# Gated quantised cross-product and causal attention block over four batches

A Trainium2 kernel in raw Bass, and a series of changes to it. Each change is traced through the code, then its result is given.

The kernel runs four batches: a prologue handles the first batch's front end, then `per_batch` runs a register-indexed loop of two passes and two unrolled passes, each working on batch `b` and, but for the last, preparing batch `b + 1`. GpSimd turns layernorm statistics into scales and shifts and does the scaling up and magic-number rounding of context and activation tiles in `tile_buf`. ScalarE applies layernorms, exponentials and the high halves of split operands. VectorE finds maxima and scales and forms most low halves, while TensorE transposes and multiplies through PSUM banks. Explicit semaphores with counts that grow by a fixed amount per batch order everything, and the `Chain` helper orders dependent instructions on one engine.

## The inputs

The reference program's inputs, by name, type and shape:

~~~text
x: float32 [4, 512, 512]
ctx_2048: float32 [4, 512, 512]
g_xattn: float32 [1]
g_ffn: float32 [1]
L0_ffn_Wa: float32 [512, 1536]
L0_ffn_Wp: float32 [512, 512]
L0_ffn_w_std: float32 [16]
L0_ffn_w_rec: float32 [16]
~~~

## The kernel

This version passes the check below. Parts that the changes do not touch are left out, as marked.

~~~python
import concourse.bass as bass
from concourse import mybir
from concourse.alu_op_type import AluOpType as ALU
from contextlib import ExitStack
FP32 = mybir.dt.float32
FP32R = mybir.dt.float32r
BF16 = mybir.dt.bfloat16
U16 = mybir.dt.uint16
U32 = mybir.dt.uint32
ACT = mybir.ActivationFunctionType
AX = mybir.AxisListType
B, T, C = 4, 512, 512
H, D, R = 16, 32, 8
DS = D - R
P = 128
PV_ROWS = 64 + D + 1
NT = T // P
NK = C // P
NF = 3 * C
STEPS = H // 2
SLOTS = 4
SCALE = float(D) ** -0.5
FP8_MAX, ACT_EPS, W_EPS, LN_EPS = 448.0, 1e-4, 1e-6, 1e-5
MAGIC, MIN_NORMAL, EXPONENT_BITS = 1.5 * 2.0 ** 20, 2.0 ** -6, 0x7F80
MAX_UNITS = [[(3, 0)], [(2, 0), (0, 384)], [(1, 0)]]
EXP_UNITS = [[(0, 0)], [(1, 0), (3, 384)], [(2, 0)]]
PROB_COL = [0, 512, 1024, 896]
UNIT_COL = [0, 512, 1024]
UNIT_LEN = [512, 512, 256]
FILL = [
    ["Q2", "W0", "", "W1"],
    ["K2", "W2", "", "W3"],
    ["Q3", "", "", ""],
    ["K3", "X0", "", "X1"],
    ["S0", "X2", "S1", "X3"],
    ["S2", "H0", "H1", "S3"],
    ["", "H2", "H3", "A0"],
    ["q0", "A1", "k0", "q1 k1"],
]
LAST_FILL = [
    ["Q2", "", "", "K2"],
    ["Q3", "", "", ""],
    ["K3", "", "", "Y0"],
    ["Y1", "", "", ""],
    ["Y2", "", "", "Y3"],
    ["Y4", "", "", ""],
    ["Y5", "", "", "Y6"],
    ["", "", "", "Y7"],
]
DOWN = {(0, 0): [0], (0, 2): [1], (1, 0): [2], (1, 2): [3],
        (3, 0): [4], (3, 2): [5], (4, 0): [6], (4, 2): [7]}
LN1 = {(1, 0): [0], (1, 1): [1], (1, 3): [2], (2, 0): [3]}
LN2 = {(5, 0): [0, 1], (6, 0): [2, 3]}
DVE_CHAIN, POOL_CHAIN = 40, 13
def pieces(u, gap, more, ctx_more):
    for name in (FILL if more else LAST_FILL)[u][gap].split():
        if name[0] != "A" or ctx_more:
            yield name[0], int(name[1])
class Chain:
    def __init__(self, eng, sem):
        self.eng, self.sem, self.base, self.n = eng, sem, 0, 0
    def __call__(self, ins, wait=lambda eng, sem, count: eng.wait_ge(sem, count)):
        self.n += 1
        ins.then_inc(self.sem, 1)
        wait(self.eng, self.sem, self.base + self.n)
    def at(self, base):
        self.base, self.n = base, 0
def flamingo_block(nc, x, ctx, g_xattn, g_ffn, wa, wp, w_std, w_rec, out):
    es = ExitStack()
    with es:
        def sb(name, shape, dt=FP32):
            return es.enter_context(nc.sbuf_tensor(name, shape, dt))
        def pb(name, dt=FP32):
            return es.enter_context(nc.psum_tensor(name, [P, 512], dt))
        def sem(name):
            return es.enter_context(nc.semaphore(name))
        w_hi, w_lo = sb("w_hi", [P, NK, NF], FP32R), sb("w_lo", [P, NK, NF], FP32R)
        wp_hi, wp_lo = sb("wp_hi", [P, NK, C], FP32R), sb("wp_lo", [P, NK, C], FP32R)
# ... lines 79 to 85 left out
        ctx_raw = sb("ctx_raw", [P, NT, C])
        tile_buf = sb("tile_buf", [P, 4, C])
        v_aug = sb("v_aug", [P, NT, H, D + 1])
        work = sb("work", [P, 4608])
# ... lines 90 to 92 left out
        def magic(n, k):
            if isinstance(n, int) and n == 0:
                place = (values if k < NT else x_all[:, 1, 2, :])[:, 256 * (k % 2):256 * (k % 2) + 256]
            else:
                place = ctx_raw[:, k % NT, 0:256]
            return place.bitcast(BF16)
# ... lines 99 to 124 left out
        rstd1, rstd2 = sb("rstd1", [P, NT]), sb("rstd2", [P, NT])
        shift1, shift2 = sb("shift1", [P, NT]), sb("shift2", [P, NT])
        row_max = sb("row_max", [P, 2, 8])
        neg_max = sb("neg_max", [8, P], FP32R)
# ... lines 129 to 140 left out
        s_tanh = sem("s_tanh")
        s_root = sem("s_root")
        s_diag, s_spread = sem("s_diag"), sem("s_spread")
        s_wload = [sem(f"s_wload{i}") for i in range(NK + 1)]
        s_wscaled = sem("s_wscaled")
        s_whi = sem("s_whi")
        s_wlo = sem("s_wlo")
        s_wvlo = sem("s_wvlo")
        s_xround = sem("s_xround")
        s_xup = sem("s_xup")
        s_xload = [sem(f"s_xload{i}") for i in range(NT)]
        s_ctxload = [sem(f"s_ctxload{i}") for i in range(NT)]
        s_amax = sem("s_amax")
        s_amaxt = sem("s_amaxt")
        s_top = sem("s_top")
        s_topt = sem("s_topt")
        s_wscale = sem("s_wscale")
        s_var1, s_rstd1 = sem("s_var1"), sem("s_rstd1")
        s_rstd2 = sem("s_rstd2")
        s_xscale = sem("s_xscale")
        s_scaled = sem("s_scaled")
        s_magic = sem("s_magic")
        s_round = sem("s_round")
        s_quant = sem("s_quant")
        s_xc, s_xn = sem("s_xc"), sem("s_xn")
        s_hn = sem("s_hn")
        s_turn = sem("s_turn")
        s_thi, s_tlo = sem("s_thi"), sem("s_tlo")
        s_cross, s_x1 = sem("s_cross"), sem("s_x1")
        s_qk, s_qkhi, s_qklo = sem("s_qk"), sem("s_qkhi"), sem("s_qklo")
        s_v, s_vcopy = sem("s_v"), sem("s_vcopy")
        s_stack = [sem(f"s_stack{i}") for i in range(SLOTS)]
        s_negrow = [sem(f"s_negrow{i}") for i in range(SLOTS)]
        s_sm, s_max = sem("s_sm"), sem("s_max")
        s_mt, s_neg = sem("s_mt"), sem("s_neg")
        s_st, s_exp = sem("s_st"), sem("s_exp")
        s_causal = sem("s_causal")
        s_pv = sem("s_pv")
        s_pvcopy, s_pvt = sem("s_pvcopy"), sem("s_pvt")
        s_norm = sem("s_norm")
        s_yt, s_yhi, s_ylo = sem("s_yt"), sem("s_yhi"), sem("s_ylo")
        s_wpmm = sem("s_wpmm")
        s_outt = sem("s_outt")
        s_store = sem("s_store")
        s_dve = sem("s_dve")
        s_pool = sem("s_pool")
        FIRST_OUT = NT
        def wait_apart(eng, sem, count):
            if not isinstance(count, int):
                count = eng.to_reg(count)
                eng.wait_ge(s_begun, 1)
            eng.wait_ge(sem, count)
        def per_batch(eng, body):
            with eng.Fori(0, B - 2) as b:
                body(b, True, True)
            body(B - 2, True, False)
            body(B - 1, False, False)
        def x_tile(n, i):
            return x_all[:, n % 2, i, :] if isinstance(n, int) else x_all[:, bass.ds(n % 2, 1), i, :]
        def like_x(ap, n):
            return ap if isinstance(n, int) else ap.unsqueeze(1)
        def late_output(b):
            return isinstance(b, int) and b == B - 2
        FIRST_TURNS = [(name[0], int(name[1])) for name in "W0 X0 W1 W2 W3 X1 X2 X3 H0 H1 H2 H3".split()]
        def first_bank(p):
            return (turn_bank, exp_bank[0])[p % 2]
        block = es.enter_context(nc.Block())
        @block.sync
        def _(sp):
# ... lines 210 to 212 left out
            def load_tiles(n, parity):
                for i in range(NT):
                    sp.dma_start(x_all[:, parity, i, :], x_v[n, i, :, :]).then_inc(s_xload[i], 16)
            def load_ctx(n):
                for i in range(NT):
                    if isinstance(n, int):
                        src, dst = ctx_v[n, i, :, :], ctx_raw[:, i, :]
                    else:
                        src = ctx_v[bass.ds(n, 1), i, :, :].rearrange("a p c -> p a c")
                        dst = ctx_raw[:, i:i + 1, :]
                    sp.dma_start(dst, src).then_inc(s_ctxload[i], 16)
            def stack(n, u, first=False):
                g, s = u // 2, u % SLOTS
                if not first:
# ... lines 227 to 237 left out
            for k in range(NK):
                sp.dma_start(raw_w[k], wa_v[:, k, :]).then_inc(s_wload[k], 16)
            sp.wait_ge(s_scaled, NT)
            load_ctx(1)
            sp.wait_ge(s_wvlo, NK)
# ... lines 243 to 271 left out
                if not late_output(b):
                    wait_apart(sp, s_store, 16 * NT * b + 16 * NT)
            with sp.Fori(0, B - 2) as b:
                body(b, True, True)
            body(B - 2, True, False)
            body(B - 1, False, False)
        @block.gpsimd
        def _(pool):
            chain = Chain(pool, s_pool)
            pool.memset(neg_half[:], -0.5).then_inc(s_begun, 1)
            chain(pool.memset(ident[:], 0.0))
            chain(pool.affine_select(out=ident[:], in_=ident[:], compare_op=ALU.not_equal, fill=1.0,
                                     base=0, pattern=[[-1, P]], channel_multiplier=1))
            pool.wait_ge(s_pool, 2)
            pool.memset(causal[:, 0:T - P], 0.0).then_inc(s_const, 1)
            chain(pool.memset(causal[:, T - P:T], 0.0))
            pool.affine_select(out=causal[:, T - P:T], in_=causal[:, T - P:T], compare_op=ALU.is_ge, fill=-3.0e38,
                               base=0, pattern=[[-1, P]], channel_multiplier=1).then_inc(s_const, 1)
            pool.wait_ge(s_const, 2)
            pool.memset(k_stack[96:97, :, :, :].bitcast(FP32), 1.0).then_inc(s_const, 1)
            pool.wait_ge(s_const, 3)
            pool.memset(v_aug[:, :, :, D:D + 1], 1.0)
            pool.memset(half, 0.5)
            chain(pool.memset(ones, 1.0))
            def inv_std(n, mv, rstd, shift, lo, hi, var_sem, count):
                wait_apart(pool, var_sem, count)
                pool.tensor_scalar(shift[:, lo:hi], mv[:, lo:hi, 0], -1.0, None, ALU.mult)
                chain(pool.tensor_scalar(rstd[:, lo:hi], mv[:, lo:hi, 1], LN_EPS, None, ALU.add))
                return pool.tensor_tensor(rstd[:, lo:hi], rstd[:, lo:hi], neg_half[:, lo:hi], ALU.pow)
            def inv_std1(n):
                inv_std(n, mv1, rstd1, shift1, 0, NT, s_var1, n + 1).then_inc(s_rstd1, 1)
            def inv_std2(n, pair):
                lo, hi = 2 * pair, 2 * pair + 2
                chain(inv_std(n, mv2, rstd2, shift2, lo, hi, s_x1, NT * n + 2 * pair + 2))
                pool.tensor_tensor(shift2[:, lo:hi], shift2[:, lo:hi], rstd2[:, lo:hi], ALU.mult).then_inc(s_rstd2, 1)
            def blocks(ap):
                return ap.rearrange("p (k c) -> p k c", k=NK)
            def spread(scales):
                return scales.unsqueeze(2).broadcast_to([P, NK, P])
            def scale_up(n, k):
                buf = tile_buf[:, k % 4, :]
                if k < NT:
                    if k == 0:
                        pool.wait_ge(s_wscale, n + 1)
                    if not (isinstance(n, int) and n == 0):
                        pool.wait_ge(s_turn, 12 * n - 3 + k)
                    src, up = ctx_raw[:, k, :], w_up[:, NK * k:NK * k + NK]
                else:
                    pool.wait_ge(s_xscale, NT * n + k - NT + 1)
                    src, up = buf, x_up[:, k - NT, :]
                pool.tensor_tensor(blocks(buf), blocks(src), spread(up), ALU.mult).then_inc(s_scaled, 1)
            def quantise(n, k):
                buf = tile_buf[:, k % 4, :]
                pool.wait_ge(s_magic, 8 * n + k + 1)
                chain(pool.tensor_tensor(buf, buf, magic(n, k), ALU.add))
                pool.tensor_tensor(buf, buf, magic(n, k), ALU.subtract).then_inc(s_round, 1)
            def zero_future(b, u, j):
                wait_apart(pool, s_exp, 48 * b + 6 * u + 3 * j + 3)
                three = prob[j].rearrange("p (a c) -> p a c", c=256)[:, 0:5:2, 0:P]
# ... lines 331 to 337 left out
            def weight_lo(k):
                raw, tail = raw_w[k], tails[k]
                v0 = 2 * H * DS
                pool.wait_ge(s_whi, k + 1)
                hi = w_hi[:, k, :].bitcast(FP32)
                qk = w_lo[:, k, 0:2 * C].rearrange("p (h e) -> p h e", e=D)
                qk_h = hi[:, 0:2 * C].rearrange("p (h e) -> p h e", e=D)
                pool.tensor_tensor(qk[:, :, 0:DS], raw[:, 0:v0].rearrange("p (h e) -> p h e", e=DS),
                                   qk_h[:, :, 0:DS], ALU.subtract)
                pool.tensor_tensor(qk[:, :, DS:D], tail.rearrange("p q h e -> p (q h) e"),
                                   qk_h[:, :, DS:D], ALU.subtract).then_inc(s_wlo, 1)
            def weight_lo_v(k):
                v0 = 2 * H * DS
                pool.tensor_tensor(w_lo[:, k, 2 * C:NF], raw_w[k][:, v0:v0 + C],
                                   w_hi[:, k, 2 * C:NF].bitcast(FP32), ALU.subtract).then_inc(s_wvlo, 1)
            def first_round(i):
                buf = first_x[:, i, :]
                pool.wait_ge(s_magic, NT + i)
                chain(pool.tensor_tensor(buf, buf, magic(0, NT + i), ALU.add))
                pool.tensor_tensor(buf, buf, magic(0, NT + i), ALU.subtract).then_inc(s_round, 1)
            inv_std1(0)
            pool.wait_ge(s_small, 96)
            chain(pool.tensor_scalar(root_col[:], root_col[:], 1e-8, None, ALU.max))
            pool.tensor_tensor(root_col[:], root_col[:], half, ALU.pow).then_inc(s_root, 1)
            scale_up(0, 0)
            scale_up(0, 1)
            for k in range(NT):
                quantise(0, k)
                if k + 2 < NT:
                    scale_up(0, k + 2)
            first_round(1)
            first_round(2)
            first_round(3)
            weight_lo(0)
            weight_lo(1)
            inv_std2(0, 0)
            weight_lo(2)
            inv_std2(0, 1)
            weight_lo(3)
            for k in (3, 0, 1, 2):
                weight_lo_v(k)
            pool.sem_inc(s_scaled, NT)
            pool.sem_inc(s_round, 1)
            scale_up(1, 0)
            scale_up(1, 1)
            quantise(1, 0)
            scale_up(1, 2)
            quantise(1, 1)
            scale_up(1, 3)
            quantise(1, 2)
            quantise(1, 3)
            pool.wait_ge(s_whi, NK + 1)
            pool.tensor_tensor(wp_lo[:], raw_wp, wp_hi[:].bitcast(FP32), ALU.subtract).then_inc(s_wvlo, 1)
            first = chain.n
            def body(b, more, ctx_more):
                n = b + 1
                if more:
                    chain.at(first + POOL_CHAIN * b)
                mid = {2: [(scale_up, n, 5)],
                       3: [(quantise, n, 5), (scale_up, n, 7)]}
                after = {0: [(inv_std1, n)],
                         1: [(scale_up, n, 4)],
                         2: [(quantise, n, 4), (scale_up, n, 6)],
                         3: [(quantise, n, 6), (quantise, n, 7)],
                         4: [(inv_std2, n, 0)],
                         5: [(inv_std2, n, 1)]}
# ... lines 404 to 414 left out
                if ctx_more:
                    assert chain.n == POOL_CHAIN, ("POOL_CHAIN", chain.n)
            per_batch(pool, body)
        @block.tensor
        def _(pe):
            def split_product(dst, l_hi, l_lo, r_hi, r_lo, done):
                for k in range(NK):
                    pe.matmul(dst, l_hi(k), r_hi(k), start=(k == 0), stop=False)
                    pe.matmul(dst, l_hi(k), r_lo(k), start=False, stop=False)
                    last = pe.matmul(dst, l_lo(k), r_hi(k), start=False, stop=(k == NK - 1))
                last.then_inc(done, 1)
            def turn(src, done, bank=turn_bank):
                for k in range(NK):
                    last = pe.transpose(bank[:, P * k:P * k + P], src[:, P * k:P * k + P], ident[:])
                last.then_inc(done, 1)
            def ctx_turn(i, n):
                if i == 0:
                    if not (isinstance(n, int) and n == 0):
                        pe.wait_ge(s_tlo, 12 * n)
                    wait_apart(pe, s_amax, n + 1)
                    pe.transpose(turn_bank[0:NT * NK, 0:P], w_amax[:], ident[:]).then_inc(s_amaxt, 1)
                else:
                    wait_apart(pe, s_top, n + 1)
                    pe.transpose(turn_bank[:, 0:NT * NK], w_top_row, ident[0:NT * NK, 0:NT * NK]).then_inc(s_topt, 1)
            def rows_of(t, i):
                return lambda k: t[:, k, P * i:P * i + P]
            def cols_of(t, lo, n):
                return lambda k: t[:, k, lo:lo + n]
            def side(kind, i, n, more, first=False):
                if kind in "WX":
                    k = i + (NT if kind == "X" else 0)
# ... lines 446 to 449 left out
                elif kind == "H":
                    pe.wait_ge(s_hn, NT * n + i + 1)
                    pe.wait_ge(s_tlo, 12 * n + 8 + i)
                    turn(tile_buf[:, i % 4, :], s_turn)
                elif kind == "A":
                    ctx_turn(i, n + 1)
                elif kind == "S":
                    if i >= 2:
                        pe.wait_ge(s_x1, NT * n + i - 1)
                    elif not first:
                        pe.wait_ge(s_qklo, 8 * n - 1 + i)
# ... lines 461 to 470 left out
                else:
                    w, g = (0 if kind in "qQ" else 1), i
                    if g == 0:
                        pe.wait_ge(s_x1, NT * n + 3 + w)
                    elif g == 2:
                        pe.wait_ge(s_vcopy, NT * n + 3 + w)
# ... lines 477 to 484 left out
                    split_product(mm_bank[w][:], cols_of(w_hi, at, P), cols_of(w_lo, at, P),
                                  cols_of(xt_hi, 0, T), cols_of(xt_lo, 0, T), s_qk)
            def scores_for_max(n, u, j, k, first=False):
                s, unit = u % SLOTS, 3 * j + k
                if unit == 0:
# ... lines 490 to 498 left out
            def transpose_max(n, u):
                pe.wait_ge(s_max, 48 * n + 6 * u + 6)
                pe.transpose(turned_max, row_max[:, u % 2, :], ident[:]).then_inc(s_mt, 1)
# ... lines 502 to 524 left out
            def turn_values(b, u):
                pe.wait_ge(s_pvcopy, 8 * b + u + 1)
                for i in range(NT):
                    last = pe.transpose(pv_bank[:, P * i:P * i + PV_ROWS], values[0:PV_ROWS, P * i:P * i + P],
                                        ident[0:PV_ROWS, 0:PV_ROWS])
                last.then_inc(s_pvt, 1)
            def turn_y(b, i):
                if i == 0:
                    pe.wait_ge(s_norm, 8 * b + 8)
                if i == 3:
                    pe.wait_ge(s_ylo, NT * b + 2)
                turn(y[:, i, :], s_yt, y_bank[i])
# ... lines 537 to 548 left out
            def out_product(b, i, more):
                if i < 2 and more:
                    pe.wait_ge(s_vcopy, NT * b + NT + 3 + i)
                else:
                    pe.wait_ge(s_outt, FIRST_OUT + NT * b + i - 1)
                out_half(b, 2 * i)
                out_half(b, 2 * i + 1)
            def late_half(half):
                b, i = B - 2, half // 2
                if half % 2 == 0 and i < 2:
                    pe.wait_ge(s_qklo, 8 * (B - 1) + 7 + i)
                elif half % 2 == 0:
                    pe.wait_ge(s_outt, FIRST_OUT + NT * b + i - 1)
                out_half(b, half)
# ... lines 563 to 566 left out
            pe.wait_ge(s_diag, 1)
            pe.matmul(exp_bank[1][:, 0:2 * H], ones, root_diag, start=True, stop=True).then_inc(s_spread, 1)
            for p, (kind, i) in enumerate(FIRST_TURNS):
                if kind in "WX":
                    pe.wait_ge(s_quant, p + 1)
                else:
                    pe.wait_ge(s_hn, i + 1)
                if p >= 2:
                    pe.wait_ge(s_tlo, p - 1)
# ... lines 576 to 599 left out
            def body(b, more, ctx_more):
                def fill(u, gap):
                    for kind, i in pieces(u, gap, more, ctx_more):
                        if kind == "Y":
                            late_half(i)
                        else:
                            side(kind, i, b if kind in "VQK" else b + 1, more)
                def max_pair(n, u, pair):
                    for unit in (2 * pair, 2 * pair + 1):
                        scores_for_max(n, u, unit // 3, unit % 3)
                def exp_pair(u, pair):
                    for unit in (2 * pair, 2 * pair + 1):
                        scores_t(b, u, unit // 3, unit % 3)
# ... lines 613 to 656 left out
                    for i in range(NT):
                        out_product(b, i, more)
            per_batch(pe, body)
        @block.scalar
        def _(act):
            act.dma_start(gates[:, 0:1], g_xattn.partition_broadcast(P)).then_inc(s_small, 16)
            act.dma_start(gates[:, 1:2], g_ffn.partition_broadcast(P)).then_inc(s_small, 16)
            act.dma_start(wsr[:, 0, :], w_std.partition_broadcast(P)).then_inc(s_small, 16)
            act.dma_start(wsr[:, 1, :], w_rec.partition_broadcast(P)).then_inc(s_small, 16)
            act.dma_start(root_col[0:H, :], w_std.rearrange("(h o) -> h o", o=1)).then_inc(s_small, 16)
            act.dma_start(root_col[H:2 * H, :], w_rec.rearrange("(h o) -> h o", o=1)).then_inc(s_small, 16)
            act.wait_ge(s_small, 96)
            act.activation(gates[:], gates[:], ACT.Tanh).then_inc(s_tanh, 1)
            def turned_hi(k, n):
                act.wait_ge(s_turn, 12 * n + k + 1)
                dst = (wt_hi if k < NT else xt_hi)[:, :, P * (k % 4):P * (k % 4) + P]
                act.activation(dst, turn_bank[:].rearrange("p (k c) -> p k c", k=NK), ACT.Copy).then_inc(s_thi, 1)
            def scale_down(n, k):
                act.wait_ge(s_round, 8 * n + k + 1)
                for j in range(NK):
                    down = w_down[:, NK * k + j:NK * k + j + 1] if k < NT else x_down[:, k - NT, j:j + 1]
                    part = tile_buf[:, k % 4, P * j:P * j + P]
                    last = act.activation(part, part, ACT.Copy, scale=down)
                last.then_inc(s_quant, 1)
            def layernorm_x(n, i, first=False):
                if i == 0:
                    wait_apart(act, s_rstd1, n + 1)
                if not first:
                    wait_apart(act, s_turn, 12 * n + i + 1)
                buf = first_x[:, i, :] if first else tile_buf[:, i, :]
                act.activation(like_x(buf, n), x_tile(n, i), ACT.Identity, bias=shift1[:, i:i + 1]).then_inc(s_xc, 1)
                act.wait_ge(s_xc, NT * n + i + 1)
                act.activation(buf, buf, ACT.Copy, scale=rstd1[:, i:i + 1]).then_inc(s_xn, 1)
            def layernorm_x1(n, i):
                if i % 2 == 0:
                    wait_apart(act, s_rstd2, 2 * n + i // 2 + 1)
                wait_apart(act, s_turn, 12 * n + NT + i + 1)
                act.activation(like_x(tile_buf[:, i, :], n), x_tile(n, i), ACT.Identity,
                               bias=shift2[:, i:i + 1], scale=rstd2[:, i:i + 1]).then_inc(s_hn, 1)
            def first_scale_up(i):
                act.wait_ge(s_xscale, i)
                for j in range(NK):
                    part = first_x[:, i, P * j:P * j + P]
                    last = act.activation(part, part, ACT.Copy, scale=x_up[:, i, j:j + 1])
                last.then_inc(s_xup, 1)
            def qk_split_hi(w, g, n, first=False):
                if not first and w == 0:
                    for s in (2 * g % SLOTS, 2 * g % SLOTS + 1):
                        act.wait_ge(s_stack[s], 192 * (2 * n + g // 2))
                act.wait_ge(s_qk, 8 * n + 2 * g + w + 1)
                act.activation(qk_hi[:, g % 2, w, :], mm_bank[w][:], ACT.Copy).then_inc(s_qkhi, 1)
            def side(kind, i, n):
                if kind in "WXH":
                    turned_hi("WXH".index(kind) * NT + i, n)
                elif kind == "V":
                    act.wait_ge(s_v, NT * n + i + 1)
                    act.activation(v_aug[:, i, :, 0:D], mm_bank[i % 2][:].rearrange("p (h d) -> p h d", h=H),
                                   ACT.Copy).then_inc(s_vcopy, 1)
                elif kind in "qkQK":
                    qk_split_hi(0 if kind in "qQ" else 1, i, n)
            def negate_max(n, u):
                s = u % SLOTS
                act.wait_ge(s_mt, 8 * n + u + 1)
                act.activation(neg_max[:], turned_max, ACT.Copy, scale=-1.0).then_inc(s_neg, 1)
                act.wait_ge(s_neg, 8 * n + u + 1)
                act.dma_start(q_stack[96:97, s, :, :].rearrange("p j (i t) -> p (j i) t", i=NT).bitcast(FP32),
                              neg_max[:].bitcast(FP32)).then_inc(s_negrow[s], 16)
            def copy_values(b, u):
                act.wait_ge(s_pv, 8 * b + u + 1)
                act.activation(values[0:PV_ROWS, :], pv_bank[0:PV_ROWS, :], ACT.Copy).then_inc(s_pvcopy, 1)
            def exponentials(b, u, j, k):
                act.wait_ge(s_st, 48 * b + 6 * u + 3 * j + k + 1)
                act.activation(prob[j][:, UNIT_COL[k]:UNIT_COL[k] + UNIT_LEN[k]],
                               exp_bank[(3 * j + k) % 2][:, 0:UNIT_LEN[k]], ACT.Exp, scale=SCALE).then_inc(s_exp, 1)
            def first_hi(p):
                kind, i = FIRST_TURNS[p]
                act.wait_ge(s_turn, p + 1)
                act.activation((wt_hi if kind == "W" else xt_hi)[:, :, P * i:P * i + P],
                               first_bank(p)[:].rearrange("p (k c) -> p k c", k=NK), ACT.Copy).then_inc(s_thi, 1)
            def first_down(p):
                kind, i = FIRST_TURNS[p]
# ... lines 738 to 748 left out
            def weight_hi(k):
# ... lines 750 to 755 left out
                act.activation(w_hi[:, k, 2 * C:NF], raw[:, 2 * H * DS:2 * H * DS + C],
                               ACT.Copy).then_inc(s_whi, 1)
            for i in range(NT):
                layernorm_x(0, i, first=True)
# ... lines 760 to 778 left out
            act.wait_ge(s_wload[NK], 16)
            act.activation(wp_hi[:], raw_wp, ACT.Copy).then_inc(s_whi, 1)
            for i in range(3):
                side("V", i, 0)
# ... lines 783 to 785 left out
            def body(b, more, ctx_more):
                def fill(u, gap):
                    for kind, i in pieces(u, gap, more, ctx_more):
                        if kind not in "YA":
                            side(kind, i, b if kind in "VQK" else b + 1)
                def down(u, gap):
                    for k in DOWN.get((u, gap), []) if more else []:
                        scale_down(b + 1, k)
                def exp_pair(u, pair):
                    for unit in (2 * pair, 2 * pair + 1):
                        exponentials(b, u, unit // 3, unit % 3)
                def y_hi(i):
                    act.wait_ge(s_yt, NT * b + i + 1)
                    act.activation(wt_hi[:, :, P * i:P * i + P], y_bank[i][:].rearrange("p (k c) -> p k c", k=NK),
                                   ACT.Copy).then_inc(s_yhi, 1)
                def evacuate(u, gap):
                    fill(u, gap)
                    if more:
                        for i in LN1.get((u, gap), []):
                            layernorm_x(b + 1, i)
                        for i in LN2.get((u, gap), []):
                            layernorm_x1(b + 1, i)
                    down(u, gap)
# ... lines 809 to 831 left out
        def _(dve):
            chain = Chain(dve, s_dve)
            def ctx_maximum(n, i):
                dve.wait_ge(s_ctxload[i], 16 * n + 16)
                last = dve.tensor_reduce(w_amax[:, NK * i:NK * i + NK],
                                         ctx_raw[:, i, :].rearrange("p (k c) -> p k c", k=NK),
                                         AX.X, ALU.max, apply_absolute_value=True)
                if i == NT - 1:
                    last.then_inc(s_amax, 1)
            def scales(amax, up, down, eps):
                chain(dve.tensor_scalar(down, amax, eps, None, ALU.max))
                chain(dve.reciprocal(up, down))
                dve.tensor_scalar(up, up, FP8_MAX, None, ALU.mult)
                return dve.tensor_scalar(down, down, 1.0 / FP8_MAX, None, ALU.mult)
            def ctx_top(n):
                dve.wait_ge(s_amaxt, n + 1)
                chain(dve.tensor_reduce(w_top, turn_bank[0:NT * NK, 0:P], AX.X, ALU.max))
                dve.tensor_copy(w_top_row, w_top.broadcast_to([NT * NK, P])).then_inc(s_top, 1)
            def ctx_scales(n):
                dve.wait_ge(s_topt, n + 1)
                scales(turn_bank[:, 0:NT * NK], w_up[:], w_down[:], W_EPS).then_inc(s_wscale, 1)
            def x_stat(n, i):
                wait_apart(dve, s_xload[i], 16 * n + 16)
                last = dve.bn_stats(bn1[:, i, :], x_tile(n, i))
                if i == NT - 1:
                    chain(last, wait_apart)
                    for t in range(NT):
                        last = dve.bn_aggr(mv1[:, t, :], bn1[:, t, :])
                    last.then_inc(s_var1, 1)
            def x_scales(n, i, first=False):
                buf = first_x[:, i, :] if first else tile_buf[:, i, :]
                dve.wait_ge(s_xn, NT * n + i + 1)
                chain(dve.tensor_reduce(x_amax[:, i, :], buf.rearrange("p (k c) -> p k c", k=NK),
                                        AX.X, ALU.max, apply_absolute_value=True))
                last = scales(x_amax[:, i, :], x_up[:, i, :], x_down[:, i, :], ACT_EPS)
                if first and i == 0:
                    chain(last)
                else:
                    last.then_inc(s_xscale, 1)
            def rounding(n, k):
                dve.wait_ge(s_scaled, 8 * n + k + 1)
                m = magic(n, k)
                chain(dve.tensor_scalar(m.bitcast(U16), tile_buf[:, k % 4, :].bitcast(U16)[:, 1::2],
                                        EXPONENT_BITS, None, ALU.bitwise_and))
                dve.tensor_scalar(m, m, MIN_NORMAL, MAGIC, ALU.max, ALU.mult).then_inc(s_magic, 1)
            def turned_lo(k, n):
                dve.wait_ge(s_thi, 12 * n + k + 1)
                hi, lo = (wt_hi, wt_lo) if k < NT else (xt_hi, xt_lo)
                cols = slice(P * (k % 4), P * (k % 4) + P)
                dve.tensor_tensor(lo[:, :, cols], turn_bank[:].rearrange("p (k c) -> p k c", k=NK),
                                  hi[:, :, cols].bitcast(FP32), ALU.subtract).then_inc(s_tlo, 1)
            def residual(n, i):
                dve.wait_ge(s_cross, NT * n + i + 1)
                chain(dve.scalar_tensor_tensor(x_tile(n, i), like_x(mm_bank[i % 2][:], n), gates[:, 0:1],
                                               x_tile(n, i), ALU.mult, ALU.add), wait_apart)
                chain(dve.bn_stats(bn2[:, i, :], x_tile(n, i)), wait_apart)
                dve.bn_aggr(mv2[:, i, :], bn2[:, i, :]).then_inc(s_x1, 1)
            def qk_split_lo(w, g, n):
                dve.wait_ge(s_qkhi, 8 * n + 2 * g + w + 1)
                dve.tensor_tensor(qk_lo[:, g % 2, w, :], mm_bank[w][:], qk_hi[:, g % 2, w, :].bitcast(FP32),
                                  ALU.subtract).then_inc(s_qklo, 1)
            def side(kind, i, n):
                if kind in "WXH":
                    turned_lo("WXH".index(kind) * NT + i, n)
                elif kind == "S":
                    residual(n, i)
                elif kind in "qkQK":
                    qk_split_lo(0 if kind in "qQ" else 1, i, n)
# ... lines 900 to 908 left out
            def normalise(b, u):
                dve.wait_ge(s_pvt, 8 * b + u + 1)
                pv = pv_bank[:].rearrange("p (i j e) -> p j i e", j=2, i=NT)
                rd = rden[:].rearrange("p (j i) -> p j i", j=2)
                chain(dve.reciprocal(rd, pv[:, :, :, D]))
                dve.tensor_tensor(y[:, :, 2 * D * u:2 * D * u + 2 * D].rearrange("p i (j d) -> p j i d", j=2),
                                  pv[:, :, :, 0:D], rd.unsqueeze(3).broadcast_to([P, 2, NT, D]),
                                  ALU.mult).then_inc(s_norm, 1)
            def first_magic(i):
                if i:
                    dve.wait_ge(s_xup, i)
                if i == 3:
                    dve.wait_ge(s_round, NT + 1)
                m = magic(0, NT + i)
                chain(dve.tensor_scalar(m.bitcast(U16), first_x[:, i, :].bitcast(U16)[:, 1::2],
                                        EXPONENT_BITS, None, ALU.bitwise_and))
                return dve.tensor_scalar(m, m, MIN_NORMAL, MAGIC, ALU.max, ALU.mult)
            def first_rounding(i):
                buf = first_x[:, i, :]
                blocks = buf.rearrange("p (k c) -> p k c", k=NK)
                chain(dve.tensor_tensor(blocks, blocks, x_up[:, i, :].unsqueeze(2).broadcast_to([P, NK, P]), ALU.mult))
                chain(first_magic(i))
                chain(dve.tensor_tensor(buf, buf, magic(0, NT + i), ALU.add))
                dve.tensor_tensor(buf, buf, magic(0, NT + i), ALU.subtract).then_inc(s_xround, 1)
            def first_lo(p):
                kind, i = FIRST_TURNS[p]
                dve.wait_ge(s_thi, p + 1)
                hi, lo = (wt_hi, wt_lo) if kind == "W" else (xt_hi, xt_lo)
                cols = slice(P * i, P * i + P)
                dve.tensor_tensor(lo[:, :, cols], first_bank(p)[:].rearrange("p (k c) -> p k c", k=NK),
                                  hi[:, :, cols].bitcast(FP32), ALU.subtract).then_inc(s_tlo, 1)
            def weight_chunk(k):
                raw, tail = raw_w[k], tails[k]
# ... lines 942 to 945 left out
                for q in range(2):
                    dve.tensor_tensor(std[:, q], std[:, q],
                                      wsr_root[:, 0, :].unsqueeze(2).broadcast_to([P, H, DS]), ALU.mult)
                    last = dve.tensor_tensor(low[:, q], low[:, q],
                                             wsr_root[:, 1, :].unsqueeze(2).broadcast_to([P, H, R]), ALU.mult)
                chain(last)
                chain(dve.tensor_copy(tail, low))
                dve.copy_predicated(tail[:, 0], swap, low[:, 1])
                dve.copy_predicated(tail[:, 1], swap, low[:, 0]).then_inc(s_wscaled, 1)
            dve.memset(pv_bank[:], 0.0).then_inc(s_cleared, 1)
            for i in range(NT):
                x_stat(0, i)
            for i in range(NT):
                ctx_maximum(0, i)
            ctx_top(0)
            x_scales(0, 0, first=True)
            ctx_scales(0)
            dve.wait_ge(s_root, 1)
            dve.wait_ge(s_const, 1)
            dve.tensor_scalar(root_diag, ident[0:2 * H, 0:2 * H], root_col[:, 0:1], None,
                              ALU.mult).then_inc(s_diag, 1)
            x_scales(0, 1, first=True)
            x_scales(0, 2, first=True)
            x_scales(0, 3, first=True)
            rounding(0, 0)
            rounding(0, 1)
            first_rounding(0)
            rounding(0, 2)
            rounding(0, 3)
            first_lo(0)
            first_lo(1)
            first_lo(2)
            first_magic(1).then_inc(s_magic, 1)
            first_lo(3)
            first_magic(2).then_inc(s_magic, 1)
            first_lo(4)
            chain(dve.tensor_scalar(swap, wsr[:, 1, :].unsqueeze(2).broadcast_to([P, H, R]), 0.1, None,
                                    ALU.is_gt))
            dve.wait_ge(s_spread, 1)
            chain(dve.tensor_copy(wsr_root[:].rearrange("p q h -> p (q h)"), exp_bank[1][:, 0:2 * H]))
            first_magic(3).then_inc(s_magic, 1)
            first_lo(5)
            weight_chunk(0)
            weight_chunk(1)
            weight_chunk(2)
            first_lo(6)
            dve.wait_ge(s_tanh, 1)
            residual(0, 0)
            first_lo(7)
            residual(0, 1)
            weight_chunk(3)
            residual(0, 2)
            residual(0, 3)
            for i in range(NT):
                ctx_maximum(1, i)
            first_lo(8)
            first_lo(9)
            first_lo(10)
            first_lo(11)
            dve.sem_inc(s_magic, 1)
            dve.sem_inc(s_xscale, 1)
            qk_split_lo(0, 0, 0)
            ctx_top(1)
# ... lines 1009 to 1040 left out
            def body(b, more, ctx_more):
# ... lines 1042 to 1044 left out
                def fill(u, gap):
                    for kind, i in pieces(u, gap, more, ctx_more):
                        if kind == "A":
                            (ctx_scales if i else ctx_top)(n + 1)
                        elif kind != "Y":
                            side(kind, i, b if kind in "VQK" else n)
                        elif i % 2:
                            output(B - 2, i // 2)
                def output(b, i):
                    dve.wait_ge(s_wpmm, NT * b + i + 1)
                    dve.scalar_tensor_tensor(x_tile(b, i), like_x(mm_bank[i % 2][:], b), gates[:, 1:2],
                                             x_tile(b, i), ALU.mult, ALU.add).then_inc(s_outt, 1)
                def beside(u, gap):
                    for f, k in own.get((u, gap), []) if more else []:
                        f(n, k)
                    for f, k in own_ctx.get((u, gap), []) if ctx_more else []:
                        f(n + 1, k)
                def max_pair(n, u, pair):
                    for unit in (2 * pair, 2 * pair + 1):
                        maxima(n, u, unit // 3, unit % 3)
# ... lines 1065 to 1082 left out
                def y_lo(i):
                    dve.wait_ge(s_yhi, NT * b + i + 1)
                    dve.tensor_tensor(wt_lo[:, :, P * i:P * i + P], y_bank[i][:].rearrange("p (k c) -> p k c", k=NK),
                                      wt_hi[:, :, P * i:P * i + P].bitcast(FP32), ALU.subtract).then_inc(s_ylo, 1)
# ... lines 1087 to 1102 left out
_INS = ["x", "ctx_2048", "g_xattn", "g_ffn", "L0_ffn_Wa", "L0_ffn_Wp", "L0_ffn_w_std", "L0_ffn_w_rec"]
def kernel(**inputs):
# ... lines 1105 to 1109 left out
    for name in _INS:
        a = np.ascontiguousarray(inputs[name])
        arrays[f"in_{name}"] = a
        args.append(nc.dram_tensor(f"in_{name}", a.shape, mybir.dt.from_np(a.dtype), kind="ExternalInput").ap())
    out = nc.dram_tensor("out", (B, T, C), FP32, kind="ExternalOutput").ap()
# ... lines 1115 to 1118 left out
~~~

## The check

Each version is built for the chip and then run in the instruction-level simulator with its race detector on. The run must end, and the outputs must be finite and agree with the reference within bounds. A version can fail by a data race (a PSUM bank conflict among them), a semaphore race, a deadlock, NaN or inf, wrong values, a read of memory that it has not written, or a refusal by the build. The simulator fills memory that was never written with NaN and refuses most reads of bytes that still belong to an earlier tile.

## Change 1, to the kernel above

~~~diff
--- before.py
+++ after.py
@@ -974,9 +974,11 @@
             rounding(0, 3)
             first_lo(0)
             first_lo(1)
+            x_scales(0, 2, first=True)
             first_lo(2)
             first_magic(1).then_inc(s_magic, 1)
             first_lo(3)
+            x_scales(0, 3, first=True)
             first_magic(2).then_inc(s_magic, 1)
             first_lo(4)
             chain(dve.tensor_scalar(swap, wsr[:, 1, :].unsqueeze(2).broadcast_to([P, H, R]), 0.1, None,
~~~

The change adds second calls of `x_scales` for tiles 2 and 3 of the first batch, among the `first_lo` steps on the Vector engine, and leaves the earlier calls in place. Two things are to be checked: whether `first_x` still holds unscaled rows, untouched by `first_scale_up`, whenever `x_scales` reads it, and whether every count of `s_xscale` still matches the scales its waiters expect.

`first_scale_up(i)` waits for `s_xscale` at `i` and then rewrites `first_x[:, i, :]` in place. The kept calls for tiles 1, 2 and 3 raise that count to 1, 2 and 3. The added calls wait for `s_xn` at 3 and 4, counts the kept calls have already met, so that wait does not keep the rows unscaled. Scaled rows have block maxima of about 448, which would turn `x_up` and `x_down` into about one. Such wrong values would show when outputs are compared.

`x_scales(0, 0, first=True)` ends in `chain(last)`, so the three kept calls give 3, the two added ones 5, and `dve.sem_inc(s_xscale, 1)` gives 6 in place of 4. `scale_up(1, 4)` waits for 4 + 4 - 4 + 1 = 5, which was the increment of `x_scales(1, 0)` and is now met in the prologue.

GpSimd therefore reads `x_up[:, 0, :]` in `spread(up)` with no order against VectorE's `dve.tensor_scalar(up, up, FP8_MAX, None, ALU.mult)` for batch 1. The race detector stops at this unordered pair, before any comparison.

Verdict: it fails with a data race.

Result: the version failed with a data race.

~~~text
RaceCondition: Single-core race (core 0)
READ(x_up) without proper synchronization with prior op WRITE(x_up) which is DVE instruction #204, but this READ is only synchronized with DVE instructions through #199.
Prior Instruction I-5165 : DVE TensorScalarPtr wait:S[s_dve]>=R[DVE_tmp_5162] out=[dt.float32@x_up_set:[[16, 128], [1, 4]]] in=[dt.float32@x_up_set:[[16, 128], [1, 4]], 448] op0=AluOpType.mult reverse0=False op1=AluOpType.bypass reverse1=False apply_transpose=False is_tensor_scalar_addr=False is_scalar_tensor_tensor=False is_tensor_tensor_scan=False negate_second_output=False 
[cut]
~~~

## Change 2, to the kernel above

This one passes the check and is taken as given; a later change starts from it.

~~~diff
--- before.py
+++ after.py
@@ -51,7 +51,7 @@
         (3, 0): [4], (3, 2): [5], (4, 0): [6], (4, 2): [7]}
 LN1 = {(1, 0): [0], (1, 1): [1], (1, 3): [2], (2, 0): [3]}
 LN2 = {(5, 0): [0, 1], (6, 0): [2, 3]}
-DVE_CHAIN, POOL_CHAIN = 40, 13
+DVE_CHAIN, POOL_CHAIN = 40, 14
 def pieces(u, gap, more, ctx_more):
     for name in (FILL if more else LAST_FILL)[u][gap].split():
         if name[0] != "A" or ctx_more:
@@ -162,7 +162,7 @@
         s_magic = sem("s_magic")
         s_round = sem("s_round")
         s_quant = sem("s_quant")
-        s_xc, s_xn = sem("s_xc"), sem("s_xn")
+        s_xn = sem("s_xn")
         s_hn = sem("s_hn")
         s_turn = sem("s_turn")
         s_thi, s_tlo = sem("s_thi"), sem("s_tlo")
@@ -293,17 +293,16 @@
             pool.memset(v_aug[:, :, :, D:D + 1], 1.0)
             pool.memset(half, 0.5)
             chain(pool.memset(ones, 1.0))
-            def inv_std(n, mv, rstd, shift, lo, hi, var_sem, count):
+            def inv_std(n, mv, rstd, shift, lo, hi, var_sem, rstd_sem, count):
                 wait_apart(pool, var_sem, count)
                 pool.tensor_scalar(shift[:, lo:hi], mv[:, lo:hi, 0], -1.0, None, ALU.mult)
                 chain(pool.tensor_scalar(rstd[:, lo:hi], mv[:, lo:hi, 1], LN_EPS, None, ALU.add))
-                return pool.tensor_tensor(rstd[:, lo:hi], rstd[:, lo:hi], neg_half[:, lo:hi], ALU.pow)
+                chain(pool.tensor_tensor(rstd[:, lo:hi], rstd[:, lo:hi], neg_half[:, lo:hi], ALU.pow))
+                pool.tensor_tensor(shift[:, lo:hi], shift[:, lo:hi], rstd[:, lo:hi], ALU.mult).then_inc(rstd_sem, 1)
             def inv_std1(n):
-                inv_std(n, mv1, rstd1, shift1, 0, NT, s_var1, n + 1).then_inc(s_rstd1, 1)
+                inv_std(n, mv1, rstd1, shift1, 0, NT, s_var1, s_rstd1, n + 1)
             def inv_std2(n, pair):
-                lo, hi = 2 * pair, 2 * pair + 2
-                chain(inv_std(n, mv2, rstd2, shift2, lo, hi, s_x1, NT * n + 2 * pair + 2))
-                pool.tensor_tensor(shift2[:, lo:hi], shift2[:, lo:hi], rstd2[:, lo:hi], ALU.mult).then_inc(s_rstd2, 1)
+                inv_std(n, mv2, rstd2, shift2, 2 * pair, 2 * pair + 2, s_x1, s_rstd2, NT * n + 2 * pair + 2)
             def blocks(ap):
                 return ap.rearrange("p (k c) -> p k c", k=NK)
             def spread(scales):
@@ -678,21 +677,21 @@
                     part = tile_buf[:, k % 4, P * j:P * j + P]
                     last = act.activation(part, part, ACT.Copy, scale=down)
                 last.then_inc(s_quant, 1)
+            def layernorm(n, i, rstd, shift, first=False):
+                buf = first_x[:, i, :] if first else tile_buf[:, i, :]
+                return act.activation(like_x(buf, n), x_tile(n, i), ACT.Identity,
+                                      bias=shift[:, i:i + 1], scale=rstd[:, i:i + 1])
             def layernorm_x(n, i, first=False):
                 if i == 0:
-                    wait_apart(act, s_rstd1, n + 1)
+                    act.wait_ge(s_rstd1, n + 1)
                 if not first:
-                    wait_apart(act, s_turn, 12 * n + i + 1)
-                buf = first_x[:, i, :] if first else tile_buf[:, i, :]
-                act.activation(like_x(buf, n), x_tile(n, i), ACT.Identity, bias=shift1[:, i:i + 1]).then_inc(s_xc, 1)
-                act.wait_ge(s_xc, NT * n + i + 1)
-                act.activation(buf, buf, ACT.Copy, scale=rstd1[:, i:i + 1]).then_inc(s_xn, 1)
+                    act.wait_ge(s_turn, 12 * n + i + 1)
+                layernorm(n, i, rstd1, shift1, first).then_inc(s_xn, 1)
             def layernorm_x1(n, i):
                 if i % 2 == 0:
-                    wait_apart(act, s_rstd2, 2 * n + i // 2 + 1)
-                wait_apart(act, s_turn, 12 * n + NT + i + 1)
-                act.activation(like_x(tile_buf[:, i, :], n), x_tile(n, i), ACT.Identity,
-                               bias=shift2[:, i:i + 1], scale=rstd2[:, i:i + 1]).then_inc(s_hn, 1)
+                    act.wait_ge(s_rstd2, 2 * n + i // 2 + 1)
+                act.wait_ge(s_turn, 12 * n + NT + i + 1)
+                layernorm(n, i, rstd2, shift2).then_inc(s_hn, 1)
             def first_scale_up(i):
                 act.wait_ge(s_xscale, i)
                 for j in range(NK):
~~~

## Change 3, on top of change 2

This one passes the check and is taken as given; a later change starts from it.

~~~diff
--- before.py
+++ after.py
@@ -685,12 +685,12 @@
                 if i == 0:
                     act.wait_ge(s_rstd1, n + 1)
                 if not first:
-                    act.wait_ge(s_turn, 12 * n + i + 1)
+                    wait_apart(act, s_turn, 12 * n + i + 1)
                 layernorm(n, i, rstd1, shift1, first).then_inc(s_xn, 1)
             def layernorm_x1(n, i):
                 if i % 2 == 0:
                     act.wait_ge(s_rstd2, 2 * n + i // 2 + 1)
-                act.wait_ge(s_turn, 12 * n + NT + i + 1)
+                wait_apart(act, s_turn, 12 * n + NT + i + 1)
                 layernorm(n, i, rstd2, shift2).then_inc(s_hn, 1)
             def first_scale_up(i):
                 act.wait_ge(s_xscale, i)
~~~

## Change 4, on top of change 3

~~~diff
--- before.py
+++ after.py
@@ -683,13 +683,13 @@
                                       bias=shift[:, i:i + 1], scale=rstd[:, i:i + 1])
             def layernorm_x(n, i, first=False):
                 if i == 0:
-                    act.wait_ge(s_rstd1, n + 1)
+                    wait_apart(act, s_rstd1, n + 1)
                 if not first:
                     wait_apart(act, s_turn, 12 * n + i + 1)
                 layernorm(n, i, rstd1, shift1, first).then_inc(s_xn, 1)
             def layernorm_x1(n, i):
                 if i % 2 == 0:
-                    act.wait_ge(s_rstd2, 2 * n + i // 2 + 1)
+                    wait_apart(act, s_rstd2, 2 * n + i // 2 + 1)
                 wait_apart(act, s_turn, 12 * n + NT + i + 1)
                 layernorm(n, i, rstd2, shift2).then_inc(s_hn, 1)
             def first_scale_up(i):
~~~

The change puts `wait_apart` back for the `s_rstd1` and `s_rstd2` waits, so every wait in the two layernorm functions uses it while the single fused activation stays. Two things are to be checked: whether each register-indexed activation in `layernorm` is left with operands and waits the build accepts, and whether `s_rstd1` rises only after `shift1` holds its product with `rstd1`.

`layernorm` passes an `x_tile` indexed by `bass.ds(n % 2, 1)`, a `[P, 1]` bias and a `[P, 1]` scale, the operands that `layernorm_x1` has in the kernel above. There, too, both of its waits go through `wait_apart`, so `layernorm_x` and `layernorm_x1` now emit that same accepted sequence. For the integer `n` of the prologue `wait_apart` is one `wait_ge`. The `s_begun` wait is met from GpSimd's first memset on, and the counts `n + 1`, `2 * n + i // 2 + 1` and those of `s_turn` are untouched.

In `inv_std` GpSimd writes `shift` as minus mean, adds `LN_EPS` into `rstd` under `chain`, raises it to minus one half under `chain`, and then multiplies `shift` by `rstd`. Only that product carries `.then_inc(rstd_sem, 1)`. The Trainium skill's page "GPSIMD Engine Reference" has each core serve its own 16 partitions and an instruction complete once all cores' writes have landed. The two `s_pool` waits order the power before the product, the first write of `shift` stands ahead of both on the same cores, as in the `inv_std2` of the kernel above, and the increment follows the product, so `s_rstd1` at `n + 1` covers the finished `shift1`.

Verdict: it passes the check.

Result: the version passed the check.

## Change 5, to the kernel above

~~~diff
--- before.py
+++ after.py
@@ -376,7 +376,6 @@
             weight_lo(3)
             for k in (3, 0, 1, 2):
                 weight_lo_v(k)
-            pool.sem_inc(s_scaled, NT)
             pool.sem_inc(s_round, 1)
             scale_up(1, 0)
             scale_up(1, 1)
~~~

The change removes the GpSimd instruction that adds `NT` to `s_scaled` between the first batch's work and `scale_up(1, 0)`. Two things are to be checked: whether `s_scaled` can still reach the `8 * n + k + 1` that `rounding` waits for from the second batch on, and whether `quantise`, waiting on `s_magic`, and the `scale_up` calls behind it can still proceed.

In the first batch `scale_up(0, 0)` to `scale_up(0, 3)` raise `s_scaled` to 4; the four activation tiles go through `first_x` without raising it. The removed line supplied the other 4, so that batch 1 began at 8. Now `scale_up(1, 0)` and `scale_up(1, 1)` bring the count to 5 and 6, while VectorE's `rounding(1, 0)` waits for `8 * n + k + 1` = 9.

After those two calls GpSimd reaches `quantise(1, 0)`, which waits for `s_magic` at 9. `rounding(0, k)` gives 4, `first_magic` 3 and `dve.sem_inc(s_magic, 1)` 1, so `s_magic` stands at 8, and the ninth increment is the last instruction of `rounding(1, 0)`. The `scale_up` calls that would lift `s_scaled` from 6 to 9 all stand behind `quantise(1, 0)`.

The circle is closed: VectorE needs three more from GpSimd, and GpSimd needs one from VectorE. The Trainium skill's page "PSUM — Partial Sum Buffer" calls the VectorE queue strict FIFO, so later `qk_split_lo` calls never raise `s_qklo`, and TensorE starves behind VectorE. The kernel deadlocks.

Verdict: it deadlocks.

Result: the version deadlocked.

~~~text
DeadlockException: Deadlock detected!
simulate(): machine quiescent with 56 timeline(s) still parked — deadlock:
  core 0 I-100: parked on SemWait { wait: SyncWait { sync_type: semaphore, id: 150, ant_name: Some("s_qklo"), wait_mode: sem_ge_imm, wait_value: Some(3), wait_reg: None }, receive_overhead_ns: 0 }
  core 0 I-1398: parked on DeviceAcquire { device: Engine { engine: PE, component: WAIT_STAGE }, role: OTHER, parts: DeviceParts { mask: 65535, mode: 0 } }
  core 0 I-1398: parked on SemWait { wait: SyncWait { sync_type: semaphore, id: 162, ant_name: Some("s_max"), wait_mode: sem_ge_imm, wait_value: Some(1), wait_reg: None }, receive_overhead_ns: 29 }
  core 0 I-1400: parked on DeviceAcquire { device: Engine { engine: PE, component: WAIT_STAGE }, role: OTHER, parts: DeviceParts { mask: 65535, mode: 0 } }
[cut]
~~~
